# A change to a kernel

A Trainium2 kernel in raw Bass. Each change is traced through the code before it is run; then its result is given, and at the end why.

## The kernel

This version passes the check below. Parts that the changes do not touch are left out, as marked.

~~~python
from contextlib import ExitStack
import concourse.bass as bass
from concourse import mybir
F32 = mybir.dt.float32
ALU = mybir.AluOpType
ACT = mybir.ActivationFunctionType
P = 128
EPS = 1e-5
LOW = -40.0
HIGH = 40.0
T = 256
NT = T // P
TB = 512
NTB = TB // P
def program(nc, x, w_in, conv_w, conv_b, w_x, w_dt, b_dt, a_log, d_skip, w_out,
            w1, s1, w2, s2, h1, t1, h2, t2, w3, s3, x1_dram, out):
    BATCH, SEQ, DIM = x.shape
    DI = w_out.shape[0]
    TAPS = conv_w.shape[-1]
    NS = a_log.shape[0]
    HID = w1.shape[1]
    KD, ET, KH = DIM // P, DI // P, HID // P
    CHUNKS = BATCH * SEQ // T
    PER_SEQ = SEQ // T
    CB = BATCH * SEQ // TB
    HALO = TAPS - 1
    ROW_B, ROW_C, ROW_DT = 0, 32, 64
    assert DIM == 2 * P and DI == 4 * P and NT == 2 and NS % 2 == 0 and CHUNKS % 2 == 0 and CHUNKS >= 4
    x_rows = x.rearrange("b (c n p) d -> p (b c) n d", p=P, n=NT)
    x1_rows = x1_dram.rearrange("b (c n p) d -> p (b c) n d", p=P, n=NT)
    x1_rows_b = x1_dram.rearrange("b (c n p) d -> p (b c) n d", p=P, n=NTB)
    out_rows = out.rearrange("b (c n p) d -> p (b c) n d", p=P, n=NTB)
    with ExitStack() as ctx:
        def sb(name, shape, dt=F32, where=ctx):
            return where.enter_context(nc.sbuf_tensor(name, shape, dt))
        def sem(name):
            return ctx.enter_context(nc.semaphore(name))
        ident = sb("ident", [P, P])
        eps = sb("eps", [P, 1])
        w1_sb = sb("w1_sb", [P, KD, HID])
        w2_sb = sb("w2_sb", [P, KD, HID])
        h1_sb = sb("h1_sb", [P, KH, HID])
        h2_sb = sb("h2_sb", [P, KH, HID])
        w3_sb = sb("w3_sb", [P, KH, DIM])
        scales = sb("scales", [P, 4, KH])
        s3_row = sb("s3_row", [P, DIM])
        a_only = ctx.enter_context(ExitStack())
# ... lines 48 to 81 left out
        gsig = sb("gsig", [P, NT, DI], where=a_only)
        g = sb("g", [P, NT, DI], where=a_only)
        gT = gsig[:].rearrange("p n d -> p (n d)").rearrange("p (e t) -> p e t", t=T)
        x_res = sb("x_res", [P, 2, NT, DIM], where=a_only)
        x1_sb = sb("x1_sb", [P, 2, NT, DIM], where=a_only)
        a_only.close()
        xb = sb("xb", [P, 2, NTB, DIM])
        bn_b = sb("bn_b", [P, NTB, 6])
        mv_b = sb("mv_b", [P, NTB, 2])
        log_var_b = sb("log_var_b", [P, NTB])
        rstd_b = sb("rstd_b", [P, NTB])
        xn_b = sb("xn_b", [P, NTB, DIM])
        xnT_b = sb("xnT_b", [P, KD, TB])
        silu_b = sb("silu_b", [P, 2, TB])
        act1 = sb("act1", [P, KH, TB])
        act2 = sb("act2", [P, KH, TB])
        prod_b = sb("prod_b", [P, NTB, DIM])
        out_sb = sb("out_sb", [P, 2, NTB, DIM])
        banks = ctx.enter_context(nc.psum_tensor("banks", [P, 8, 512], F32))
        decay = [banks[:, 2 * s:2 * s + 2, :].rearrange("p b t -> p (b t)").rearrange("p (e t) -> p e t", t=T) for s in range(2)]
        turned = [banks[:, 4 + n, :] for n in range(NT)]
        front_bank = banks[:, 6, :]
        post_bank = banks[:, 7, :]
        ring = [banks[:, n, :] for n in range(6)]
        weights_in = sem("weights_in")
        mlp_weights_in = sem("mlp_weights_in")
# ... lines 108 to 140 left out
        def after(eng, s, value):
            if not (isinstance(value, int) and value <= 0):
                eng.wait_ge(s, value)
        FJ = 10
        F_XN, F_XP, F_CONV, F_SSM, F_C, F_DT, F_ACC = 0, 1, 3, 5, 6, 7, 8
        PE_FRONT = {2: 0, 3: 1, 4: 2, 5: 3, 6: 4, 9: 5, 10: 6, 11: 7, 12: 8, 14: 9}
        PE_POST = {5: 0, 7: 1, 9: 2}
        PJ = 3
        PAIRS = NS // 2
        def front_job(c, k):
            return FJ * c + k
# ... lines 152 to 159 left out
        LONG, SHORT = PAIRS + PJ, PAIRS
        def post_bank_base(c):
            return 2 if isinstance(c, int) and c == 0 else 2 + SHORT + LONG * (c - 1)
        def post_bank_job(c, job):
            first, last = (isinstance(c, int) and c == n for n in (0, CHUNKS - 1))
            return post_bank_base(c) + post_bank_order(not first, not last)[job]
        def pair_job(c, k):
            if k >= 2:
                return post_bank_job(c, ("b", k))
            if isinstance(c, int) and c == 0:
                return k
            return post_bank_job(c - 1, ("b", PAIRS + k))
        def post_job(c, j):
            if isinstance(c, int) and c == CHUNKS - 1:
                return post_bank_base(c) + LONG - 2 + j
            return post_bank_job(c + 1, ("p", j))
        def bodies(front, scan, post, start, eng):
            def body(c, par, has_front, has_post):
                def between(n):
                    if has_post:
                        post(c - 1, 1 - par, n)
                    if has_front:
                        front(c + 1, 1 - par, n)
                scan(c, par, between, has_front)
            for n in range(NS):
                front(0, 0, n)
            start()
            body(0, 0, True, False)
            body(1, 1, True, True)
            with eng.Fori(1, CHUNKS // 2 - 1) as pair:
                body(2 * pair, 0, True, True)
                body(2 * pair + 1, 1, True, True)
            body(CHUNKS - 2, 0, True, True)
            body(CHUNKS - 1, 1, False, True)
            for n in range(NS):
                post(CHUNKS - 1, 1, n)
# ... lines 196 to 202 left out
        RING = 6
        J_L1, J_H1 = 0, 2 * KH
        J_T = J_H1 + KH
        J_H2 = J_T + KD
        J_OUT = J_H2 + KH
        BJOBS = J_OUT + NTB // 2
# ... lines 209 to 211 left out
        stats_b_ready = sem("stats_b_ready")
        logvar_b_done = sem("logvar_b_done")
        rstd_b_ready = sem("rstd_b_ready")
        xn_b_ready = sem("xn_b_ready")
        ring_full = sem("ring_full")
        ring_taken = [sem(f"ring_taken{n}") for n in range(RING)]
        xnT_b_ready = sem("xnT_b_ready")
        silu_b_ready = sem("silu_b_ready")
        gated_ready = sem("gated_ready")
        hidden1_ready = sem("hidden1_ready")
        hidden2_ready = sem("hidden2_ready")
        prod_ready = sem("prod_ready")
        out_ready = sem("out_ready")
        out_stored = sem("out_stored")
        def ring_job(c, k):
            if isinstance(c, int) and c == CB - 1 and k >= J_H2:
                k -= KD
            return (KD + k) % RING, KD + BJOBS * c + k, BJOBS // RING * c + (KD + k) // RING
        def turn_job(c, d):
            return (d % RING, d, 0) if isinstance(c, int) and c == 0 else ring_job(c - 1, J_T + d)
        def bodies_b(eng, body):
            body(0, 0, True)
            body(1, 1, True)
            with eng.Fori(1, CB // 2 - 1) as pair:
                body(2 * pair, 0, True)
                body(2 * pair + 1, 1, True)
            body(CB - 2, 0, True)
            body(CB - 1, 1, False)
        block = ctx.enter_context(nc.Block())
        @block.sync
        def _(sp):
            sp.dma_start(w_in_sb[:], w_in.rearrange("(k p) n -> p k n", p=P)).then_inc(weights_in, 16)
            sp.dma_start(conv_w_sb[:], conv_w.rearrange("(e p) o k -> p e (o k)", p=P)).then_inc(weights_in, 16)
            for dst, src in ((conv_b_sb, conv_b), (w_dt_sb, w_dt), (b_dt_sb, b_dt), (d_sb, d_skip)):
# ... lines 246 to 254 left out
            def both(first, first_value, second, second_value):
                values = [v if isinstance(v, int) else sp.snap(v) for v in (first_value, second_value)]
                sp.wait_ge(setup, 6)
                after(sp, first, values[0])
                after(sp, second, values[1])
            def load_x(c, par):
                both(xn_ready, c - 1, x_in, 16 * c)
                sp.dma_start(x_sb[:, par:par + 1], x_rows[:, bass.ds(c, 1)]).then_inc(x_in, 16)
            def load_res(c, par):
                both(x1_ready, c - 1, xres_in, 16 * c)
                sp.dma_start(x_res[:, par:par + 1], x_rows[:, bass.ds(c, 1)]).then_inc(xres_in, 16)
            def store_x1(c, par):
                both(x1_ready, c + 1, x1_out, 16 * c)
                sp.dma_start(x1_rows[:, bass.ds(c, 1)], x1_sb[:, par:par + 1]).then_inc(x1_out, 16)
            load_x(0, 0)
            load_x(1, 1)
            load_res(0, 0)
            load_res(1, 1)
            for dst, src in ((w1_sb, w1), (w2_sb, w2), (h1_sb, h1), (h2_sb, h2), (w3_sb, w3)):
                sp.dma_start(dst[:], src.rearrange("(k p) n -> p k n", p=P)).then_inc(mlp_weights_in, 16)
            for k, s in enumerate((s1, s2, t1, t2)):
                sp.dma_start(scales[:, k], s).then_inc(mlp_weights_in, 16)
            sp.dma_start(s3_row[:], s3.rearrange("(o n) -> o n", o=1).to_broadcast([P, DIM])).then_inc(mlp_weights_in, 16)
            load_x(2, 0)
            load_x(3, 1)
# ... lines 280 to 288 left out
            for c in (CHUNKS - 2, CHUNKS - 1):
                store_x1(c, c % 2)
            sp.wait_ge(x1_out, 16 * CHUNKS)
            sp.wait_ge(carry_ready, NS * CHUNKS)
            def load_b(c, par):
                both(out_ready, c - 1, xb_in, 16 * c)
                sp.dma_start(xb[:, par:par + 1], x1_rows_b[:, bass.ds(c, 1)]).then_inc(xb_in, 16)
            def body(c, par, more):
                if more:
                    load_b(c + 1, 1 - par)
                both(out_ready, c + 1, out_stored, 16 * c)
                sp.dma_start(out_rows[:, bass.ds(c, 1)], out_sb[:, par:par + 1]).then_inc(out_stored, 16)
            load_b(0, 0)
            bodies_b(sp, body)
            sp.wait_ge(out_stored, 16 * CB)
        @block.gpsimd
        def _(pool):
            nc.gpsimd.memset(w_x_sb[:], 0.0).then_inc(setup, 1)
            nc.gpsimd.memset(ident[:], 1.0).then_inc(setup, 1)
            nc.gpsimd.memset(eps[:], EPS).then_inc(setup, 1)
            nc.gpsimd.memset(keep[:], 1.0).then_inc(setup, 1)
            nc.gpsimd.memset(carry[:], 0.0).then_inc(setup, 1)
            nc.gpsimd.memset(xp[:], 0.0).then_inc(setup, 1)
            pool.wait_ge(setup, 6)
            nc.gpsimd.affine_select(out=ident[:], in_=ident[:], compare_op=ALU.is_equal, fill=0.0, base=0,
                                    pattern=[[-1, P]], channel_multiplier=1).then_inc(setup, 1)
            nc.gpsimd.memset(keep[:, 0:CHUNKS:PER_SEQ], 0.0).then_inc(setup, 1)
            pool.wait_ge(setup, 8)
            def front(c, par, n):
                if n == NS - 1:
                    pool.wait_ge(dt_ready, c + 1)
                    nc.gpsimd.tensor_tensor(u[:, par], dt[:, par], xc[:], ALU.mult).then_inc(u_ready, 1)
            def scan(c, par, between, more):
                pool.wait_ge(u_ready, c + 1)
                pool.wait_ge(keep_ready, c + 1)
                def carry_out(n):
                    pool.wait_ge(scan_done, NS * c + n + 1)
                    nc.gpsimd.tensor_tensor(carry[:, n, :], h[:, n % 2, :, T - 1],
                                            keep_next[:, par:par + 1].to_broadcast([P, ET]), ALU.mult).then_inc(carry_ready, 1)
                for n in range(NS):
                    if n % 2 == 0:
                        pool.wait_ge(post_taken, pair_job(c, n // 2) + 1)
                    after(pool, scan_done, NS * c + n - 1)
                    nc.gpsimd.tensor_tensor(ub[:, n % 2], u[:, par],
                                            b_row[:, (n // 2) % 2, n % 2:n % 2 + 1, :].to_broadcast([P, ET, T]),
                                            ALU.mult).then_inc(ub_ready, 1)
                    if n >= 1:
                        carry_out(n - 1)
                    between(n)
                carry_out(NS - 1)
            bodies(front, scan, lambda c, par, n: None, lambda: None, pool)
        @block.scalar
        def _(act):
            nc.scalar.preload_act_table_set("natural_log_exp_and_others")
            act.wait_ge(weights_in, 16 * 11)
            nc.scalar.activation(neg_a[:], neg_a[:], ACT.Exp).then_inc(a_ready, 1)
            act.wait_ge(diag_ready, 1)
            act.wait_ge(setup, 8)
            def after_setup(s, value):
                value = value if isinstance(value, int) else act.snap(value)
                act.wait_ge(setup, 8)
                after(act, s, value)
            def take_front(c, k, dst, src):
                act.wait_ge(front_full, front_job(c, k) + 1)
                nc.scalar.activation(dst, src, ACT.Copy).then_inc(front_taken, 1)
            def take_acc(c, par, q):
                after(act, gm_ready, c - 1)
                take_front(c, F_ACC + q, acc[:, par, q], front_bank)
# ... lines 357 to 392 left out
            def post(c, par, n):
                if n == 3:
                    sigmoid(gsig[:], g[:], gm_ready, c + 1, gate_step, 3 * c, act)
                if n in (7, 9):
                    j = (n - 7) // 2
                    act.wait_ge(post_full, post_job(c, j) + 1)
                    nc.scalar.activation(gT[:, 2 * j:2 * j + 2], post_bank.rearrange("p (e t) -> p e t", e=2), ACT.Copy).then_inc(post_taken, 1)
            def scan(c, par, between, more):
                act.wait_ge(dt_ready, c + 1)
                after_setup(carry_ready, NS * (c - 1))
                nc.scalar.activation(keep_next[:, par:par + 1], keep[:, bass.ds(c + 1, 1)], ACT.Copy).then_inc(keep_ready, 1)
                for n in range(NS):
                    if n % 2 == 1:
                        take_pair(c, (n + 1) // 2) if n < NS - 1 else None
                    after(act, scan_done, NS * c + n - 1)
                    nc.scalar.activation(decay[n % 2], dt[:, par], ACT.Exp, scale=neg_a[:, n:n + 1]).then_inc(decay_ready, 1)
                    if n == 1:
                        take_acc(c, par, 1)
                    between(n)
            bodies(front, scan, post, lambda: None, act)
            act.wait_ge(mlp_weights_in, 16 * 10)
            def take(job, dst, func, scale, done):
                bank, place, of_bank = job
                act.wait_ge(ring_full, place + 1)
                nc.scalar.activation(dst, ring[bank], func, scale=scale).then_inc(ring_taken[bank], 1)
                act.wait_ge(ring_taken[bank], of_bank + 1)
                act.sem_inc(done, 1)
            def rstd_of(c):
                act.wait_ge(stats_b_ready, c + 1)
                nc.scalar.activation(log_var_b[:], mv_b[:, :, 1], ACT.Ln, bias=eps[:, 0:1]).then_inc(logvar_b_done, 1)
                act.wait_ge(logvar_b_done, c + 1)
                nc.scalar.activation(rstd_b[:], log_var_b[:], ACT.Exp, scale=-0.5).then_inc(rstd_b_ready, 1)
            def turned_rows(c):
                for d in range(KD):
                    take(turn_job(c, d), xnT_b[:, d], ACT.Copy, 1.0, xnT_b_ready)
            def body(c, par, more):
                for o in range(KH):
                    after(act, gated_ready, KH * c + o - 1)
                    take(ring_job(c, J_L1 + 2 * o), silu_b[:, o % 2], ACT.Silu, scales[:, 0, o:o + 1], silu_b_ready)
                if more:
                    rstd_of(c + 1)
                for o in range(KH):
                    take(ring_job(c, J_H1 + o), act2[:, o], ACT.Gelu, scales[:, 2, o:o + 1], hidden1_ready)
                if more:
                    turned_rows(c + 1)
                for o in range(KH):
                    take(ring_job(c, J_H2 + o), act1[:, o], ACT.Gelu, scales[:, 3, o:o + 1], hidden2_ready)
            rstd_of(0)
            turned_rows(0)
            bodies_b(act, body)
        @block.vector
        def _(dve):
            dve.wait_ge(weights_in, 16 * 11)
# ... lines 446 to 507 left out
            def scan(c, par, between, more):
                def recur(n):
                    dve.wait_ge(decay_ready, NS * c + n + 1)
                    dve.wait_ge(ub_ready, NS * c + n + 1)
                    for q in range(NT):
                        after(dve, turn_full[q], NS * c + n - 1)
                    after(dve, carry_ready, NS * c + n - 1)
                    for e in range(ET):
                        last = nc.vector.tensor_tensor_scan(h[:, n % 2, e], decay[n % 2][:, e], ub[:, n % 2, e],
                                                            carry[:, n, e:e + 1], ALU.mult, ALU.add)
                    last.then_inc(scan_done, 1)
                def add_y(n):
                    for q in range(NT):
                        if n == 0:
                            dve.wait_ge(front_taken, front_job(c, F_ACC) + q + 1)
                        dve.wait_ge(turn_full[q], NS * c + n + 1)
                        after(dve, y_added[q], NS * c + n)
                        nc.vector.scalar_tensor_tensor(out=acc[:, par, q], in0=turned[q], scalar=c_tok[:, par, q, n:n + 1], in1=acc[:, par, q],
                                                       op0=ALU.mult, op1=ALU.add).then_inc(y_added[q], 1)
                recur(0)
                for n in range(NS):
                    if n + 1 < NS:
                        recur(n + 1)
                    add_y(n)
                    between(n)
            bodies(front, scan, post, lambda: None, dve)
            dve.wait_ge(mlp_weights_in, 16 * 10)
            def stats_b(c, par):
                dve.wait_ge(xb_in, 16 * (c + 1))
                for q in range(NTB):
                    last = nc.vector.bn_stats(bn_b[:, q], xb[:, par, q])
                last.then_inc(bn_b_done, 1)
                dve.wait_ge(setup, 8)
                dve.wait_ge(bn_b_done, c + 1)
                for q in range(NTB):
                    last = nc.vector.bn_aggr(mv_b[:, q], bn_b[:, q])
                last.then_inc(stats_b_ready, 1)
            def normalize_b(c, par):
                dve.wait_ge(rstd_b_ready, c + 1)
                for q in range(NTB):
                    last = nc.vector.tensor_scalar(xn_b[:, q], xb[:, par, q], mv_b[:, q, 0:1], rstd_b[:, q:q + 1],
                                                   ALU.subtract, ALU.mult)
                last.then_inc(xn_b_ready, 1)
            def body(c, par, more):
                if more:
                    stats_b(c + 1, 1 - par)
                for o in range(KH):
                    bank, place, of_bank = ring_job(c, J_L1 + 2 * o + 1)
                    dve.wait_ge(silu_b_ready, KH * c + o + 1)
                    dve.wait_ge(ring_full, place + 1)
                    nc.vector.scalar_tensor_tensor(out=act1[:, o], in0=ring[bank], scalar=scales[:, 1, o:o + 1], in1=silu_b[:, o % 2],
                                                   op0=ALU.mult, op1=ALU.mult).then_inc(ring_taken[bank], 1)
                    dve.wait_ge(ring_taken[bank], of_bank + 1)
                    dve.sem_inc(gated_ready, 1)
                if more:
                    normalize_b(c + 1, 1 - par)
                for j in range(NTB // 2):
                    bank, place, of_bank = ring_job(c, J_OUT + j)
                    dve.wait_ge(ring_full, place + 1)
                    nc.vector.tensor_tensor(prod_b[:, 2 * j:2 * j + 2], ring[bank].rearrange("p (n d) -> p n d", n=2),
                                            s3_row[:].rearrange("p (o d) -> p o d", o=1).to_broadcast([P, 2, DIM]),
                                            ALU.mult).then_inc(ring_taken[bank], 1)
                    dve.wait_ge(ring_taken[bank], of_bank + 1)
                after(dve, out_stored, 16 * (c - 1))
                nc.vector.tensor_tensor(out_sb[:, par], prod_b[:], xb[:, par], ALU.add).then_inc(out_ready, 1)
            stats_b(0, 0)
            normalize_b(0, 0)
            bodies_b(dve, body)
        @block.tensor
        def _(pe):
            pe.wait_ge(weights_in, 16 * 11)
            pe.wait_ge(setup, 8)
            pe.wait_ge(diag_ready, 1)
            def select(row):
                return ident[:, row:row + 1].to_broadcast([P, P])
            def front(c, par, n):
# ... lines 584 to 587 left out
                if job == F_XN:
                    pe.wait_ge(xn_ready, c + 1)
                    for q in range(NT):
                        for d in range(KD):
# ... lines 592 to 638 left out
            def pair_rows(c, par, k):
                after(pe, post_taken, pair_job(c, k))
                for j in range(2):
                    last = nc.tensor.matmul(post_bank[:, j * T:(j + 1) * T], select(ROW_B + 2 * k + j), ssm[:, par], start=True, stop=True)
                last.then_inc(post_full, 1)
# ... lines 644 to 658 left out
            def start():
                pair_rows(0, 0, 0)
                pair_rows(0, 0, 1)
            bodies(front, scan, post, start, pe)
            pe.wait_ge(mlp_weights_in, 16 * 10)
            def free(job):
                bank, place, of_bank = job
                after(pe, ring_taken[bank], of_bank)
                return ring[bank]
            def turn_rows(c):
                pe.wait_ge(xn_b_ready, c + 1)
                for d in range(KD):
                    bank = free(turn_job(c, d))
                    for q in range(NTB):
                        last = nc.tensor.transpose(bank[:, q * P:(q + 1) * P], xn_b[:, q, d * P:(d + 1) * P], ident[:])
                    last.then_inc(ring_full, 1)
            def layer(c, job0, weights, rows, rows_ready, count):
                first = RING // 2
                tiles = [list(range(first))] + [[o] for o in range(first, KH)]
                for group in tiles:
                    banks_of = [free(ring_job(c, job0 + o)) for o in group]
                    for k in range(KH):
                        if group[0] == 0:
                            pe.wait_ge(rows_ready, KH * c + k + 1)
                        for o, bank in zip(group, banks_of):
                            last = nc.tensor.matmul(bank, weights[:, k, o * P:(o + 1) * P], rows[:, k], start=(k == 0), stop=(k == KH - 1))
                            if k == KH - 1:
                                last.then_inc(ring_full, 1)
            def body(c, par, more):
                pe.wait_ge(xnT_b_ready, KD * (c + 1))
                for o in range(KH):
                    for i, weights in enumerate((w1_sb, w2_sb)):
                        bank = free(ring_job(c, J_L1 + 2 * o + i))
                        for d in range(KD):
                            last = nc.tensor.matmul(bank, weights[:, d, o * P:(o + 1) * P], xnT_b[:, d], start=(d == 0), stop=(d == KD - 1))
                        last.then_inc(ring_full, 1)
                layer(c, J_H1, h1_sb, act1, gated_ready, KH)
                if more:
                    turn_rows(c + 1)
                layer(c, J_H2, h2_sb, act2, hidden1_ready, KH)
                banks_of = [free(ring_job(c, J_OUT + j)) for j in range(NTB // 2)]
                for half in range(2):
                    for k in range(KH):
                        if half == 0:
                            pe.wait_ge(hidden2_ready, KH * c + k + 1)
                        for j, bank in enumerate(banks_of):
                            q = 2 * j + half
                            last = nc.tensor.matmul(bank[:, half * DIM:(half + 1) * DIM], act1[:, k, q * P:(q + 1) * P], w3_sb[:, k],
                                                    start=(k == 0), stop=(k == KH - 1))
                            if half == 1 and k == KH - 1:
                                last.then_inc(ring_full, 1)
            turn_rows(0)
            bodies_b(pe, body)
_INS = ["x", "w_in", "conv_w", "conv_b", "w_x", "w_dt", "b_dt", "a_log", "d_skip", "w_out",
        "w1", "s1", "w2", "s2", "h1", "t1", "h2", "t2", "w3", "s3"]
def kernel(**inputs):
    import numpy as np
    import concourse.bacc as bacc
    from concourse.bass_utils import run_bass_kernel_spmd
    a = {k[3:]: np.asarray(v) for k, v in inputs.items()}
    def turn(w):
        return np.ascontiguousarray(w.T)
    def columns(v):
        return np.ascontiguousarray(v.reshape(-1, P).T)
    arrays = {
        "x": a["attn_x"], "w_in": turn(a["attn_W_in"]), "conv_w": a["attn_conv_w"], "conv_b": columns(a["attn_conv_b"]),
        "w_x": turn(a["attn_W_x"]), "w_dt": columns(a["attn_W_dt"]), "b_dt": columns(a["attn_b_dt"]),
        "a_log": a["attn_A_log"], "d_skip": columns(a["attn_D"]), "w_out": turn(a["attn_W_out"]),
        "w1": turn(a["ffn_w1_w"]), "s1": columns(a["ffn_w1_s"]), "w2": turn(a["ffn_w2_w"]), "s2": columns(a["ffn_w2_s"]),
        "h1": turn(a["ffn_h1_w"]), "t1": columns(a["ffn_h1_s"]), "h2": turn(a["ffn_h2_w"]), "t2": columns(a["ffn_h2_s"]),
        "w3": turn(a["ffn_w3_w"]), "s3": a["ffn_w3_s"],
    }
    nc = bacc.Bacc("TRN2", target_bir_lowering=False, num_devices=1)
    args = [nc.dram_tensor(f"in_{k}", arrays[k].shape, mybir.dt.from_np(arrays[k].dtype), kind="ExternalInput").ap() for k in _INS]
    x1 = nc.dram_tensor("x1_scratch", arrays["x"].shape, F32, kind="Internal").ap()
    out = nc.dram_tensor("out", arrays["x"].shape, F32, kind="ExternalOutput").ap()
    program(nc, *args, x1, out)
    r = run_bass_kernel_spmd(nc, [{f"in_{k}": arrays[k] for k in _INS}], core_ids=[0])
    return r.results[0]["out"]
~~~

## The check

Each version is built for the chip and then run in the instruction-level simulator with its race detector on. The run must end, and the outputs must be finite and agree with the reference within bounds. A version can fail by a data race, a semaphore race, a deadlock, NaN or inf, wrong values, a read of memory that it has not written, or a refusal by the build. The simulator fills memory that was never written with NaN and refuses most reads of bytes that still belong to an earlier tile.

## Change 1, to the kernel above

~~~diff
--- before.py
+++ after.py
@@ -2,6 +2,8 @@
 import concourse.bass as bass
 from concourse import mybir
 F32 = mybir.dt.float32
+F32R = mybir.dt.float32r
+I32 = mybir.dt.int32
 ALU = mybir.AluOpType
 ACT = mybir.ActivationFunctionType
 P = 128
@@ -24,6 +26,9 @@
     PER_SEQ = SEQ // T
     CB = BATCH * SEQ // TB
     HALO = TAPS - 1
+    PIECE = NT * DI
+    LOW_MASK = 0xFFF
+    FLAG_STEPS = (2 * KD + 2 * KH + KH * DIM // HID) * HID // PIECE + 3
     ROW_B, ROW_C, ROW_DT = 0, 32, 64
     assert DIM == 2 * P and DI == 4 * P and NT == 2 and NS % 2 == 0 and CHUNKS % 2 == 0 and CHUNKS >= 4
     x_rows = x.rearrange("b (c n p) d -> p (b c) n d", p=P, n=NT)
@@ -37,11 +42,11 @@
             return ctx.enter_context(nc.semaphore(name))
         ident = sb("ident", [P, P])
         eps = sb("eps", [P, 1])
-        w1_sb = sb("w1_sb", [P, KD, HID])
-        w2_sb = sb("w2_sb", [P, KD, HID])
-        h1_sb = sb("h1_sb", [P, KH, HID])
-        h2_sb = sb("h2_sb", [P, KH, HID])
-        w3_sb = sb("w3_sb", [P, KH, DIM])
+        mlp_shapes = {"w1": [P, KD, HID], "w2": [P, KD, HID], "h1": [P, KH, HID], "h2": [P, KH, HID], "w3": [P, KH, DIM]}
+        with ExitStack() as as_loaded:
+            full = {name: sb(f"{name}_full", shape, where=as_loaded) for name, shape in mlp_shapes.items()}
+        rounded = {name: sb(f"{name}_rounded", shape, F32R) for name, shape in mlp_shapes.items()}
+        flag = sb("flag", [1, 1], I32)
         scales = sb("scales", [P, 4, KH])
         s3_row = sb("s3_row", [P, DIM])
         a_only = ctx.enter_context(ExitStack())
@@ -82,8 +87,12 @@
         gsig = sb("gsig", [P, NT, DI], where=a_only)
         g = sb("g", [P, NT, DI], where=a_only)
         gT = gsig[:].rearrange("p n d -> p (n d)").rearrange("p (e t) -> p e t", t=T)
+        low_bits = gsig[:].rearrange("p n d -> p (n d)").bitcast(I32)
         x_res = sb("x_res", [P, 2, NT, DIM], where=a_only)
         x1_sb = sb("x1_sb", [P, 2, NT, DIM], where=a_only)
+        low_found = sb("low_found", [P, 1], I32, where=a_only)
+        not_exact = sb("not_exact", [P, 1], where=a_only)
+        ones = sb("ones", [P, 1], where=a_only)
         a_only.close()
         xb = sb("xb", [P, 2, NTB, DIM])
         bn_b = sb("bn_b", [P, NTB, 6])
@@ -91,12 +100,16 @@
         log_var_b = sb("log_var_b", [P, NTB])
         rstd_b = sb("rstd_b", [P, NTB])
         xn_b = sb("xn_b", [P, NTB, DIM])
-        xnT_b = sb("xnT_b", [P, KD, TB])
         silu_b = sb("silu_b", [P, 2, TB])
-        act1 = sb("act1", [P, KH, TB])
-        act2 = sb("act2", [P, KH, TB])
         prod_b = sb("prod_b", [P, NTB, DIM])
         out_sb = sb("out_sb", [P, 2, NTB, DIM])
+        row_shapes = {"xnT_b": [P, KD, TB], "act1": [P, KH, TB], "act2": [P, KH, TB]}
+        with ExitStack() as whole_only:
+            whole = {name: sb(f"{name}_whole", shape, where=whole_only) for name, shape in row_shapes.items()}
+        high = {name: sb(f"{name}_high", shape, F32R) for name, shape in row_shapes.items()}
+        low = {name: sb(f"{name}_low", shape, F32R) for name, shape in row_shapes.items()}
+        WIDE = 4
+        wide = sb("wide", [P, WIDE, TB])
         banks = ctx.enter_context(nc.psum_tensor("banks", [P, 8, 512], F32))
         decay = [banks[:, 2 * s:2 * s + 2, :].rearrange("p b t -> p (b t)").rearrange("p (e t) -> p e t", t=T) for s in range(2)]
         turned = [banks[:, 4 + n, :] for n in range(NT)]
@@ -223,6 +236,35 @@
         prod_ready = sem("prod_ready")
         out_ready = sem("out_ready")
         out_stored = sem("out_stored")
+        wide_ready = sem("wide_ready")
+        high_ready = sem("high_ready")
+        rows_split = sem("rows_split")
+        flag_step = sem("flag_step")
+        count_ready = sem("count_ready")
+        flag_ready = sem("flag_ready")
+        rounded_dve = sem("rounded_dve")
+        rounded_pool = sem("rounded_pool")
+        rounded_act = sem("rounded_act")
+        S_H1, S_T, S_H2 = KH, 2 * KH, 2 * KH + KD
+        SJOBS = 3 * KH + KD
+        assert 2 * SJOBS % WIDE == 0 and (KD + SJOBS * -1 + S_T) % WIDE == 0
+        def split_job(c, k):
+            if isinstance(c, int) and c == CB - 1 and k >= S_H2:
+                k -= KD
+            return KD + SJOBS * c + k
+        def split_turn(c, d):
+            return d if isinstance(c, int) and c == 0 else split_job(c - 1, S_T + d)
+        def wide_slot(par, k):
+            return (KD + SJOBS * par + k) % WIDE
+        def wide_turn_slot(par, d):
+            return wide_slot(1 - par, S_T + d)
+        def on_flag(eng, pass_b):
+            eng.wait_ge(flag_ready, 1)
+            value = eng.value_load(flag[0:1, 0:1])
+            with eng.If(value == 0):
+                pass_b(True)
+            with eng.Else():
+                pass_b(False)
         def ring_job(c, k):
             if isinstance(c, int) and c == CB - 1 and k >= J_H2:
                 k -= KD
@@ -270,7 +312,7 @@
             load_x(1, 1)
             load_res(0, 0)
             load_res(1, 1)
-            for dst, src in ((w1_sb, w1), (w2_sb, w2), (h1_sb, h1), (h2_sb, h2), (w3_sb, w3)):
+            for dst, src in ((full["w1"], w1), (full["w2"], w2), (full["h1"], h1), (full["h2"], h2), (full["w3"], w3)):
                 sp.dma_start(dst[:], src.rearrange("(k p) n -> p k n", p=P)).then_inc(mlp_weights_in, 16)
             for k, s in enumerate((s1, s2, t1, t2)):
                 sp.dma_start(scales[:, k], s).then_inc(mlp_weights_in, 16)
@@ -298,9 +340,11 @@
                     load_b(c + 1, 1 - par)
                 both(out_ready, c + 1, out_stored, 16 * c)
                 sp.dma_start(out_rows[:, bass.ds(c, 1)], out_sb[:, par:par + 1]).then_inc(out_stored, 16)
-            load_b(0, 0)
-            bodies_b(sp, body)
-            sp.wait_ge(out_stored, 16 * CB)
+            def pass_b(exact):
+                load_b(0, 0)
+                bodies_b(sp, body)
+                sp.wait_ge(out_stored, 16 * CB)
+            on_flag(sp, pass_b)
         @block.gpsimd
         def _(pool):
             nc.gpsimd.memset(w_x_sb[:], 0.0).then_inc(setup, 1)
@@ -337,6 +381,11 @@
                     between(n)
                 carry_out(NS - 1)
             bodies(front, scan, lambda c, par, n: None, lambda: None, pool)
+            pool.wait_ge(mlp_weights_in, 16 * 10)
+            def pass_b(exact):
+                if exact:
+                    nc.gpsimd.tensor_copy(rounded["h2"][:], full["h2"][:]).then_inc(rounded_pool, 1)
+            on_flag(pool, pass_b)
         @block.scalar
         def _(act):
             nc.scalar.preload_act_table_set("natural_log_exp_and_others")
@@ -411,35 +460,63 @@
                     between(n)
             bodies(front, scan, post, lambda: None, act)
             act.wait_ge(mlp_weights_in, 16 * 10)
+            def rstd_of(c):
+                act.wait_ge(stats_b_ready, c + 1)
+                nc.scalar.activation(log_var_b[:], mv_b[:, :, 1], ACT.Ln, bias=eps[:, 0:1]).then_inc(logvar_b_done, 1)
+                act.wait_ge(logvar_b_done, c + 1)
+                nc.scalar.activation(rstd_b[:], log_var_b[:], ACT.Exp, scale=-0.5).then_inc(rstd_b_ready, 1)
             def take(job, dst, func, scale, done):
                 bank, place, of_bank = job
                 act.wait_ge(ring_full, place + 1)
                 nc.scalar.activation(dst, ring[bank], func, scale=scale).then_inc(ring_taken[bank], 1)
                 act.wait_ge(ring_taken[bank], of_bank + 1)
                 act.sem_inc(done, 1)
-            def rstd_of(c):
-                act.wait_ge(stats_b_ready, c + 1)
-                nc.scalar.activation(log_var_b[:], mv_b[:, :, 1], ACT.Ln, bias=eps[:, 0:1]).then_inc(logvar_b_done, 1)
-                act.wait_ge(logvar_b_done, c + 1)
-                nc.scalar.activation(rstd_b[:], log_var_b[:], ACT.Exp, scale=-0.5).then_inc(rstd_b_ready, 1)
-            def turned_rows(c):
+            def take_wide(job, row, slot, func, scale):
+                after(act, rows_split, row - WIDE + 1)
+                take(job, wide[:, slot], func, scale, wide_ready)
+            def turned_rows(c, par, exact):
                 for d in range(KD):
-                    take(turn_job(c, d), xnT_b[:, d], ACT.Copy, 1.0, xnT_b_ready)
-            def body(c, par, more):
-                for o in range(KH):
-                    after(act, gated_ready, KH * c + o - 1)
-                    take(ring_job(c, J_L1 + 2 * o), silu_b[:, o % 2], ACT.Silu, scales[:, 0, o:o + 1], silu_b_ready)
-                if more:
-                    rstd_of(c + 1)
-                for o in range(KH):
-                    take(ring_job(c, J_H1 + o), act2[:, o], ACT.Gelu, scales[:, 2, o:o + 1], hidden1_ready)
-                if more:
-                    turned_rows(c + 1)
-                for o in range(KH):
-                    take(ring_job(c, J_H2 + o), act1[:, o], ACT.Gelu, scales[:, 3, o:o + 1], hidden2_ready)
-            rstd_of(0)
-            turned_rows(0)
-            bodies_b(act, body)
+                    if exact:
+                        take_wide(turn_job(c, d), split_turn(c, d), wide_turn_slot(par, d), ACT.Copy, 1.0)
+                    else:
+                        take(turn_job(c, d), whole["xnT_b"][:, d], ACT.Copy, 1.0, xnT_b_ready)
+            def high_gated(c, par, o):
+                row = split_job(c, o)
+                act.wait_ge(wide_ready, row + 1)
+                nc.scalar.activation(high["act1"][:, o], wide[:, wide_slot(par, o)], ACT.Copy).then_inc(high_ready, 1)
+            def pass_b(exact):
+                def body(c, par, more):
+                    for o in range(KH):
+                        if not exact:
+                            after(act, gated_ready, KH * c + o - 1)
+                        elif o >= 2:
+                            act.wait_ge(wide_ready, split_job(c, o - 2) + 1)
+                        take(ring_job(c, J_L1 + 2 * o), silu_b[:, o % 2], ACT.Silu, scales[:, 0, o:o + 1], silu_b_ready)
+                        if exact and o >= 1:
+                            high_gated(c, par, o - 1)
+                    if exact:
+                        high_gated(c, par, KH - 1)
+                    if more:
+                        rstd_of(c + 1)
+                    for o in range(KH):
+                        if exact:
+                            take_wide(ring_job(c, J_H1 + o), split_job(c, S_H1 + o), wide_slot(par, S_H1 + o), ACT.Gelu, scales[:, 2, o:o + 1])
+                        else:
+                            take(ring_job(c, J_H1 + o), whole["act2"][:, o], ACT.Gelu, scales[:, 2, o:o + 1], hidden1_ready)
+                    if more:
+                        turned_rows(c + 1, 1 - par, exact)
+                    for o in range(KH):
+                        if exact:
+                            slot = wide_slot(par, S_H2 + o - (0 if more else KD))
+                            take_wide(ring_job(c, J_H2 + o), split_job(c, S_H2 + o), slot, ACT.Gelu, scales[:, 3, o:o + 1])
+                        else:
+                            take(ring_job(c, J_H2 + o), whole["act1"][:, o], ACT.Gelu, scales[:, 3, o:o + 1], hidden2_ready)
+                if exact:
+                    nc.scalar.activation(rounded["w3"][:], full["w3"][:], ACT.Copy).then_inc(rounded_act, 1)
+                rstd_of(0)
+                turned_rows(0, 0, exact)
+                bodies_b(act, body)
+            on_flag(act, pass_b)
         @block.vector
         def _(dve):
             dve.wait_ge(weights_in, 16 * 11)
@@ -530,7 +607,31 @@
                         recur(n + 1)
                     add_y(n)
                     between(n)
+                    if isinstance(c, int) and c == 0 and n >= 2:
+                        look_at_weights(2 * (n - 2))
+                        look_at_weights(2 * (n - 2) + 1)
+            pieces = [full[name][:].rearrange("p k n -> p (k n)")[:, at:at + PIECE].bitcast(I32)
+                      for name, shape in mlp_shapes.items() for at in range(0, shape[1] * shape[2], PIECE)]
+            assert len(pieces) + 2 <= 2 * NS - 2 and len(pieces) + 3 == FLAG_STEPS
+            def look_at_weights(step):
+                if step == 0:
+                    dve.wait_ge(mlp_weights_in, 16 * 10)
+                    nc.vector.tensor_tensor(low_bits, pieces[0], pieces[1], ALU.bitwise_or).then_inc(flag_step, 1)
+                    nc.vector.memset(ones[:], 1.0).then_inc(flag_step, 1)
+                    return
+                dve.wait_ge(flag_step, step + 1)
+                last_or = len(pieces) - 2
+                if step <= last_or:
+                    nc.vector.tensor_tensor(low_bits, low_bits, pieces[step + 1], ALU.bitwise_or).then_inc(flag_step, 1)
+                elif step == last_or + 1:
+                    nc.vector.tensor_scalar(low_bits, low_bits, LOW_MASK, None, ALU.bitwise_and).then_inc(flag_step, 1)
+                elif step == last_or + 2:
+                    nc.vector.tensor_reduce(low_found[:], low_bits, mybir.AxisListType.X, ALU.max).then_inc(flag_step, 1)
+                elif step == last_or + 3:
+                    nc.vector.tensor_scalar(not_exact[:], low_found[:], 0.0, None, ALU.not_equal).then_inc(flag_step, 1)
             bodies(front, scan, post, lambda: None, dve)
+            dve.wait_ge(count_ready, 1)
+            nc.vector.tensor_copy(flag[:], ring[0][0:1, 0:1]).then_inc(flag_ready, 1)
             dve.wait_ge(mlp_weights_in, 16 * 10)
             def stats_b(c, par):
                 dve.wait_ge(xb_in, 16 * (c + 1))
@@ -548,31 +649,71 @@
                     last = nc.vector.tensor_scalar(xn_b[:, q], xb[:, par, q], mv_b[:, q, 0:1], rstd_b[:, q:q + 1],
                                                    ALU.subtract, ALU.mult)
                 last.then_inc(xn_b_ready, 1)
-            def body(c, par, more):
-                if more:
-                    stats_b(c + 1, 1 - par)
-                for o in range(KH):
-                    bank, place, of_bank = ring_job(c, J_L1 + 2 * o + 1)
-                    dve.wait_ge(silu_b_ready, KH * c + o + 1)
-                    dve.wait_ge(ring_full, place + 1)
-                    nc.vector.scalar_tensor_tensor(out=act1[:, o], in0=ring[bank], scalar=scales[:, 1, o:o + 1], in1=silu_b[:, o % 2],
-                                                   op0=ALU.mult, op1=ALU.mult).then_inc(ring_taken[bank], 1)
-                    dve.wait_ge(ring_taken[bank], of_bank + 1)
-                    dve.sem_inc(gated_ready, 1)
-                if more:
-                    normalize_b(c + 1, 1 - par)
-                for j in range(NTB // 2):
-                    bank, place, of_bank = ring_job(c, J_OUT + j)
-                    dve.wait_ge(ring_full, place + 1)
-                    nc.vector.tensor_tensor(prod_b[:, 2 * j:2 * j + 2], ring[bank].rearrange("p (n d) -> p n d", n=2),
-                                            s3_row[:].rearrange("p (o d) -> p o d", o=1).to_broadcast([P, 2, DIM]),
-                                            ALU.mult).then_inc(ring_taken[bank], 1)
-                    dve.wait_ge(ring_taken[bank], of_bank + 1)
-                after(dve, out_stored, 16 * (c - 1))
-                nc.vector.tensor_tensor(out_sb[:, par], prod_b[:], xb[:, par], ALU.add).then_inc(out_ready, 1)
-            stats_b(0, 0)
-            normalize_b(0, 0)
-            bodies_b(dve, body)
+            def gate(c, par, o, exact):
+                bank, place, of_bank = ring_job(c, J_L1 + 2 * o + 1)
+                dve.wait_ge(silu_b_ready, KH * c + o + 1)
+                dve.wait_ge(ring_full, place + 1)
+                if exact:
+                    row = split_job(c, o)
+                    after(dve, rows_split, row - WIDE + 1)
+                    dst = wide[:, wide_slot(par, o)]
+                else:
+                    dst = whole["act1"][:, o]
+                nc.vector.scalar_tensor_tensor(out=dst, in0=ring[bank], scalar=scales[:, 1, o:o + 1], in1=silu_b[:, o % 2],
+                                               op0=ALU.mult, op1=ALU.mult).then_inc(ring_taken[bank], 1)
+                dve.wait_ge(ring_taken[bank], of_bank + 1)
+                dve.sem_inc(wide_ready if exact else gated_ready, 1)
+            def take_high(row, slot, dst):
+                dve.wait_ge(wide_ready, row + 1)
+                nc.vector.tensor_copy(dst, wide[:, slot]).then_inc(high_ready, 1)
+            def take_low(row, slot, high_part, dst):
+                dve.wait_ge(high_ready, row + 1)
+                nc.vector.tensor_tensor(dst, wide[:, slot], high_part.bitcast(F32), ALU.subtract).then_inc(rows_split, 1)
+            def split(name, o, row, slot):
+                take_high(row, slot, high[name][:, o])
+                take_low(row, slot, high[name][:, o], low[name][:, o])
+            def split_turned(c, par):
+                for d in range(KD):
+                    split("xnT_b", d, split_turn(c, d), wide_turn_slot(par, d))
+            def low_gated(c, par, o):
+                take_low(split_job(c, o), wide_slot(par, o), high["act1"][:, o], low["act1"][:, o])
+            def pass_b(exact):
+                def body(c, par, more):
+                    if more:
+                        stats_b(c + 1, 1 - par)
+                    for o in range(KH):
+                        gate(c, par, o, exact)
+                        if exact and o >= 1:
+                            low_gated(c, par, o - 1)
+                    if exact:
+                        low_gated(c, par, KH - 1)
+                    if more:
+                        normalize_b(c + 1, 1 - par)
+                    if exact:
+                        for o in range(KH):
+                            split("act2", o, split_job(c, S_H1 + o), wide_slot(par, S_H1 + o))
+                        if more:
+                            split_turned(c + 1, 1 - par)
+                        for o in range(KH):
+                            split("act1", o, split_job(c, S_H2 + o), wide_slot(par, S_H2 + o - (0 if more else KD)))
+                    for j in range(NTB // 2):
+                        bank, place, of_bank = ring_job(c, J_OUT + j)
+                        dve.wait_ge(ring_full, place + 1)
+                        nc.vector.tensor_tensor(prod_b[:, 2 * j:2 * j + 2], ring[bank].rearrange("p (n d) -> p n d", n=2),
+                                                s3_row[:].rearrange("p (o d) -> p o d", o=1).to_broadcast([P, 2, DIM]),
+                                                ALU.mult).then_inc(ring_taken[bank], 1)
+                        dve.wait_ge(ring_taken[bank], of_bank + 1)
+                    after(dve, out_stored, 16 * (c - 1))
+                    nc.vector.tensor_tensor(out_sb[:, par], prod_b[:], xb[:, par], ALU.add).then_inc(out_ready, 1)
+                if exact:
+                    for name in ("w1", "w2", "h1"):
+                        nc.vector.tensor_copy(rounded[name][:], full[name][:]).then_inc(rounded_dve, 1)
+                stats_b(0, 0)
+                normalize_b(0, 0)
+                if exact:
+                    split_turned(0, 0)
+                bodies_b(dve, body)
+            on_flag(dve, pass_b)
         @block.tensor
         def _(pe):
             pe.wait_ge(weights_in, 16 * 11)
@@ -660,6 +801,9 @@
                 pair_rows(0, 0, 0)
                 pair_rows(0, 0, 1)
             bodies(front, scan, post, start, pe)
+            pe.wait_ge(flag_step, FLAG_STEPS)
+            last = nc.tensor.matmul(ring[0][0:1, 0:1], not_exact[:], ones[:], start=True, stop=True)
+            last.then_inc(count_ready, 1)
             pe.wait_ge(mlp_weights_in, 16 * 10)
             def free(job):
                 bank, place, of_bank = job
@@ -672,43 +816,71 @@
                     for q in range(NTB):
                         last = nc.tensor.transpose(bank[:, q * P:(q + 1) * P], xn_b[:, q, d * P:(d + 1) * P], ident[:])
                     last.then_inc(ring_full, 1)
-            def layer(c, job0, weights, rows, rows_ready, count):
-                first = RING // 2
-                tiles = [list(range(first))] + [[o] for o in range(first, KH)]
-                for group in tiles:
-                    banks_of = [free(ring_job(c, job0 + o)) for o in group]
-                    for k in range(KH):
-                        if group[0] == 0:
-                            pe.wait_ge(rows_ready, KH * c + k + 1)
-                        for o, bank in zip(group, banks_of):
-                            last = nc.tensor.matmul(bank, weights[:, k, o * P:(o + 1) * P], rows[:, k], start=(k == 0), stop=(k == KH - 1))
-                            if k == KH - 1:
-                                last.then_inc(ring_full, 1)
-            def body(c, par, more):
-                pe.wait_ge(xnT_b_ready, KD * (c + 1))
-                for o in range(KH):
-                    for i, weights in enumerate((w1_sb, w2_sb)):
-                        bank = free(ring_job(c, J_L1 + 2 * o + i))
-                        for d in range(KD):
-                            last = nc.tensor.matmul(bank, weights[:, d, o * P:(o + 1) * P], xnT_b[:, d], start=(d == 0), stop=(d == KD - 1))
-                        last.then_inc(ring_full, 1)
-                layer(c, J_H1, h1_sb, act1, gated_ready, KH)
-                if more:
-                    turn_rows(c + 1)
-                layer(c, J_H2, h2_sb, act2, hidden1_ready, KH)
-                banks_of = [free(ring_job(c, J_OUT + j)) for j in range(NTB // 2)]
-                for half in range(2):
-                    for k in range(KH):
-                        if half == 0:
-                            pe.wait_ge(hidden2_ready, KH * c + k + 1)
-                        for j, bank in enumerate(banks_of):
-                            q = 2 * j + half
-                            last = nc.tensor.matmul(bank[:, half * DIM:(half + 1) * DIM], act1[:, k, q * P:(q + 1) * P], w3_sb[:, k],
-                                                    start=(k == 0), stop=(k == KH - 1))
-                            if half == 1 and k == KH - 1:
-                                last.then_inc(ring_full, 1)
-            turn_rows(0)
-            bodies_b(pe, body)
+            def pass_b(exact):
+                def weights_of(name):
+                    return rounded[name] if exact else full[name]
+                def parts_of(name):
+                    return (high[name], low[name]) if exact else (whole[name],)
+                def wait_row(c, k, first_split, rows_ready):
+                    if exact:
+                        pe.wait_ge(rows_split, split_job(c, first_split + k) + 1)
+                    else:
+                        pe.wait_ge(rows_ready, KH * c + k + 1)
+                def layer(c, job0, weights, rows, first_split, rows_ready):
+                    first = RING // 2
+                    tiles = [list(range(first))] + [[o] for o in range(first, KH)]
+                    parts = parts_of(rows)
+                    for group in tiles:
+                        banks_of = [free(ring_job(c, job0 + o)) for o in group]
+                        for k in range(KH):
+                            if group[0] == 0:
+                                wait_row(c, k, first_split, rows_ready)
+                            for o, bank in zip(group, banks_of):
+                                for i, part in enumerate(parts):
+                                    last = nc.tensor.matmul(bank, weights[:, k, o * P:(o + 1) * P], part[:, k],
+                                                            start=(k + i == 0), stop=(k == KH - 1 and i == len(parts) - 1))
+                                if k == KH - 1:
+                                    last.then_inc(ring_full, 1)
+                def body(c, par, more):
+                    if exact:
+                        pe.wait_ge(rows_split, split_turn(c, KD - 1) + 1)
+                    else:
+                        pe.wait_ge(xnT_b_ready, KD * (c + 1))
+                    parts = parts_of("xnT_b")
+                    for o in range(KH):
+                        for j, weights in enumerate((weights_of("w1"), weights_of("w2"))):
+                            bank = free(ring_job(c, J_L1 + 2 * o + j))
+                            for d in range(KD):
+                                for i, part in enumerate(parts):
+                                    last = nc.tensor.matmul(bank, weights[:, d, o * P:(o + 1) * P], part[:, d],
+                                                            start=(d + i == 0), stop=(d == KD - 1 and i == len(parts) - 1))
+                            last.then_inc(ring_full, 1)
+                    layer(c, J_H1, weights_of("h1"), "act1", 0, gated_ready)
+                    if more:
+                        turn_rows(c + 1)
+                    if exact and isinstance(c, int) and c == 0:
+                        pe.wait_ge(rounded_pool, 1)
+                        pe.wait_ge(rounded_act, 1)
+                    layer(c, J_H2, weights_of("h2"), "act2", S_H1, hidden1_ready)
+                    banks_of = [free(ring_job(c, J_OUT + j)) for j in range(NTB // 2)]
+                    parts = parts_of("act1")
+                    w3_of = weights_of("w3")
+                    for half in range(2):
+                        for k in range(KH):
+                            if half == 0:
+                                wait_row(c, k, S_H2, hidden2_ready)
+                            for j, bank in enumerate(banks_of):
+                                q = 2 * j + half
+                                for i, part in enumerate(parts):
+                                    last = nc.tensor.matmul(bank[:, half * DIM:(half + 1) * DIM], part[:, k, q * P:(q + 1) * P], w3_of[:, k],
+                                                            start=(k + i == 0), stop=(k == KH - 1 and i == len(parts) - 1))
+                                if half == 1 and k == KH - 1:
+                                    last.then_inc(ring_full, 1)
+                turn_rows(0)
+                if exact:
+                    pe.wait_ge(rounded_dve, 3)
+                bodies_b(pe, body)
+            on_flag(pe, pass_b)
 _INS = ["x", "w_in", "conv_w", "conv_b", "w_x", "w_dt", "b_dt", "a_log", "d_skip", "w_out",
         "w1", "s1", "w2", "s2", "h1", "t1", "h2", "t2", "w3", "s3"]
 def kernel(**inputs):
~~~

### Trace

1. The diff, hunk by hunk.
- Header: `F32R`, `I32`.
- Constants: `PIECE`, `LOW_MASK`, `FLAG_STEPS`.
- Weights: `full[...]` in F32, closed at once, then `rounded[...]` in F32R; new `flag` [1,1] I32.
- Phase A buffers: `low_bits` as an I32 view of `gsig`; `low_found`, `not_exact`, `ones`.
- Phase B buffers: `whole` closed at once, then `high` and `low` in F32R; `wide` with 4 slots.
- Semaphores: `wide_ready`, `high_ready`, `rows_split`, `flag_step`, `count_ready`, `flag_ready`, three `rounded_*`; helpers `split_job`, `wide_slot`, `on_flag`.
- SP: loads go to `full`; phase B sits under `on_flag`.
- Pool: copies h2 under the flag.
- ACT: w3 copy, `take_wide`, `high_gated`.
- DVE: `look_at_weights` in chunk 0's scan, flag copy, splits.
- PE: count matmul into `ring[0][0:1, 0:1]`, then F32R matmuls in parts.

2. Shapes. `DIM == 2 * P` and `DI == 4 * P` give KD = 2 and PIECE = 2 * 512 = 1024. HID is not printed as a number. In `ring_job` the bank is `(KD + k) % RING`, free of c, while the place is `KD + BJOBS * c + k`; this rotation needs BJOBS = 4*KH + 4 to be a multiple of 6, so KH is 2, 5, 8, 11 and so on. The new assert `2 * SJOBS % WIDE == 0 and (KD + SJOBS * -1 + S_T) % WIDE == 0` has SJOBS = 3*KH + 2. Its second part reduces to -KH % 4 == 0. KH = 8 meets both, and the next value is 20, whose h1 alone would take 20 * 2560 * 4 = 204800 bytes per partition; with h2 this exceeds SBUF. So KH = 8, HID = 1024.
With KH = 8: SJOBS = 26, 52 % 4 = 0, and (2 - 26 + 16) % 4 = 0. The assert holds.

3. Space in phase B per partition. Weights: 8 + 8 + 32 + 32 + 8 = 88 KiB. `high` plus `low`: 2 * (4 + 16 + 16) = 72 KiB. `wide` 8, `xb` 8, `out_sb` 8, `xn_b` 4, `silu_b` 4, `prod_b` 4, `s3_row` 1, and under 1 for the rest. The sum is about 198 KiB, under the roughly 208 KiB that the Trainium skill's SBUF page leaves usable. Phase A grows by three small columns plus `flag`; its total cannot be formed.

4. Does `rounded` overlay `full` safely? Both dictionaries have the same shapes in the same order, from the same base, with 4-byte elements. Each copy reads and writes identical element positions, so h2 on Pool and w3 on ACT do not touch the DVE's w1, w2, h1. PE waits `rounded_dve >= 3` before `bodies_b` and pool and act before the h2 layer. Closed by those waits.

5. Do the phase B loads overwrite phase A buffers too early? `on_flag(sp, pass_b)` first waits `flag_ready >= 1`, which follows the DVE's phase A and the PE's count matmul. The DVE's `flag` is written before the increment. `value_load` reads after it. No fault here.

6. Number of pieces. w1: 2048/1024 = 2; w2: 2; h1: 8192/1024 = 8; h2: 8; w3: 2048/1024 = 2. `len(pieces)` = 22. `FLAG_STEPS` = (4 + 16 + 8*256//1024) * 1024 // 1024 + 3 = 25. The second half of the DVE assert, 22 + 3 == 25, holds.

7. NS. The assert asks for even NS. `PE_FRONT` has key 14 for job 9, and `front(0, 0, n)` runs for n in `range(NS)`. Job 9 is F_ACC + 1, awaited by `take_acc(c, par, 1)` through `front_full`. The passing code therefore needs n = 14 to occur, so NS >= 16. With NS = 16, `len(pieces) + 2 <= 2 * NS - 2` is 24 <= 30, true; a larger NS only loosens it.

8. `flag_step` by hand. The call sites are `look_at_weights(2 * (n - 2))` and `look_at_weights(2 * (n - 2) + 1)` for c = 0 and n >= 2.
- n = 2: step 0 waits for the weights, then increments twice: value 2. Step 1 waits for 2, ORs piece 2 in: value 3.
- n = 3: step 2 waits for 3, value 4; step 3 waits for 4, value 5.
- Middle, n = 8: step 12 waits for 13, value 14; step 13 waits for 14, value 15.
- `last_or` = 20. Step 20 (n = 12) waits for 21, value 22. Step 21 (mask) waits for 22, value 23.
- n = 13: step 22 (reduce) waits for 23, value 24; step 23 (`not_equal`) waits for 24, value 25.
The full 25 that PE awaits is reached. The last useful step is 23.

9. What happens after step 23? n = 14 calls steps 24 and 25; n = 15 calls 26 and 27. The body reads
`dve.wait_ge(flag_step, step + 1)`
before any `if step <= last_or` test, and only step 0 returns early. Step 24 waits for 25: met. Step 25 waits for 26: the value is 25, and no branch matches any step above 23, so nothing increments. Does another line raise `flag_step`? It is declared in this diff, so every use is an added line. Those are the DVE's wait and increments in `look_at_weights` and PE's `pe.wait_ge(flag_step, FLAG_STEPS)`, a wait only. No increment to 26 exists anywhere. The unmet wait sits in the DVE queue in chunk 0, after `between(14)`.

10. Could the unseen lines avoid this? The calls are in the printed `scan`, executed by `body(0, 0, True, False)` with c the integer 0. Only NS = 14 would end the calls at step 23, and step 7 excludes it. The effect spreads: `add_y(15)` never runs, chunk 1's `recur` never produces `scan_done`, and Pool, ACT, PE and SP stall on chunk progress.

11. Earlier hazards before n = 14. `gsig` is written by the DVE steps during chunk 0; the printed ACT `post` for chunk 0 starts in chunk 1's body, behind `gm_ready`. DVE `front` and the `sigmoid` body are left out, so nothing is claimed of them. The in-place ORs wait on the previous increment, which covers the same-engine read-after-write that the skill's VectorE page warns of. Both operands and output are I32 in SBUF, and the masked maximum, at most 4095, is exact in fp32. The weights are read behind `mlp_weights_in >= 160`, which is all ten DMAs. SP issues these before the waiting `load_x(2, 0)`, so step 0 cannot itself stall.

12. Remaining places, briefly. The `wide` reuse waits on `rows_split` reaching row - 3, four rows back. The count matmul waits for 25. The F32R pairs have both operands F32R. None of these is reached by the run.

13. Weighing. The wait for 26 on a semaphore whose maximum is 25 holds on every schedule and for either weight content, in the first chunk, well before any phase B code. No printed line gives an earlier fault. The expectation is a hang with the DVE stopped at step 25 of the weight inspection.

Verdict before the run: it deadlocks (chance of passing: 4 in 100).

### Result

The version deadlocked.

~~~text
DeadlockException: Deadlock detected!
simulate(): machine quiescent with 9 timeline(s) still parked — deadlock:
  The program has branches, so an instruction said to be still to come may never run.
  Core 0: DVE is stuck at I-4170 (EventSemaphore, just before kernel.py:602): flag_step (Sem161) is 25 and must be >= 26. Everything found on this core that adds to it has run; DVE I-4151 (TensorScalarPtr, kernel.py:631) is the last in program order.
  Core 0: ACT is stuck at I-1099 (Activation, kernel.py:457): scan_done (Sem122) is 16 and must be >= 17. DVE I-4185 (TensorScalarPtr, kernel.py:593) would add 1, but comes 10 instructions after I-4170, where DVE is stuck; 79 more instructions would add to it.
  Core 0: PL is stuck at I-452 (TensorTensor, kernel.py:370): scan_done (Sem122) is 16 and must be >= 17. DVE I-4185 (TensorScalarPtr, kernel.py:593) would add 1, but comes 10 instructions after I-4170, where DVE is stuck; 79 more instructions would add to it.
  Core 0: PE is stuck at I-7764 (EventSemaphore, just before kernel.py:791): scan_done (Sem122) is 16 and must be >= 17. DVE I-4185 (TensorScalarPtr, kernel.py:593) would add 1, but comes 10 instructions after I-4170, where DVE is stuck; 79 more instructions would add to it.
  Core 0: SP is stuck at I-13840 (FusedRegOps, just before kernel.py:310): x1_read
~~~

## Trying a fix

Step 9 of the trace found this fault: the message's `flag_step` at 25 with a wait for 26 is step 25 of `look_at_weights`, and the `scan_done` 16 against 17 of ACT, PL and PE follows from it. Steps past `last_or + 3` must leave before the wait.

~~~diff
--- before.py
+++ after.py
@@ -620,6 +620,8 @@
                     nc.vector.memset(ones[:], 1.0).then_inc(flag_step, 1)
                     return
+                last_or = len(pieces) - 2
+                if step > last_or + 3:
+                    return
                 dve.wait_ge(flag_step, step + 1)
-                last_or = len(pieces) - 2
                 if step <= last_or:
                     nc.vector.tensor_tensor(low_bits, low_bits, pieces[step + 1], ALU.bitwise_or).then_inc(flag_step, 1)
~~~

Steps 24 to 27 now emit nothing, while steps 0 to 23 still bring `flag_step` to the 25 that PE awaits, so the scan of chunk 0 can end. No buffer or increment is added. The risk is what the hang hid: the branches on `flag`, the F32R copies and the `wide` slots run for the first time. Their printed counts and the shared order of `wide_ready`, `high_ready` and `rows_split` agree, so a pass is likely. Chance of passing: 82 in 100.

The patched version passed the check.

The run confirms that leaving before the wait ends the hang. The patched version was not run on a chip. The patch cures the fault: steps 0 to 23 keep their waits, the count stays 25, and nothing is given up. The forecast's "the F32R copies and the `wide` slots run for the first time" is too firm: they run only where `flag` is 0, and the run does not show which branch ran. The pass calls for no further mending in the code that ran; it says nothing of the branch that did not run.

## Why change 1 failed

The deciding rule comes from the code: a wait for more than all the increments of its semaphore in the program add up to never ends. The Trainium skill's page on debugging hangs lists unsatisfiable waits as a cause, so a chip would hang too (not run). Before the change `flag_step` did not exist, and the pass of that version shows that every wait of the DVE's `scan` was met.

The trace in hindsight. The forecast of a deadlock was right. Steps 8 and 9 decided it, and they hold. Step 7 partly rested on a guess, since the line that turns n into a PE front job is left out. The result settles NS. The value 16 of `scan_done` alone would not, since any NS of 16 or more gives it at `between(14)`. But the message counts 80 further instructions that add to it (I-4185 and 79 more), and `bodies` emits `scan` six times: 6 * NS = 16 + 80, so NS is 16, and steps 24 to 27 do exist. Step 2 takes KH = 8 partly from the assert that it then calls satisfied; that the version was built and simulated is what shows that the assert holds. The doubt of step 3 (space) is likewise answered by the build of that version. The doubts of steps 4, 5 and 12 (the overlay of `rounded` on `full`, the flag and the `wide` slots) are not answered by the deadlocked run. The patched version passed with that code unchanged, which answers them for the simulator only, and for the code under `on_flag` only in the branch that its weights selected; which branch ran is not shown.

To carry over. When work is spread over a loop with more call sites than steps, run the surplus calls by hand and check that a wait placed before the branches cannot ask for a count above what the real steps supply.
